# A change to a kernel

A Trainium2 kernel in raw Bass. Each change is traced through the code before it is run; then its result is given, and at the end why.

## The kernel

This version passes the check below. Parts that the changes do not touch are left out, as marked.

~~~python
from contextlib import ExitStack
import concourse.bass as bass
from concourse import mybir
F32 = mybir.dt.float32
BF16 = mybir.dt.bfloat16
I32 = mybir.dt.int32
I16 = mybir.dt.int16
ALU = mybir.AluOpType
ACT = mybir.ActivationFunctionType
AX_X = mybir.AxisListType.X
P = 128
HEADS = 8
PARTS = 3
WIN = P // PARTS
ROWS_W = WIN * PARTS
TILES = 4
ROWS = P * TILES
RING = 4
EPS = 1e-5
Z_EPS = 1e-6
CLIP = 5.0
ROUND = 1.5 * 2.0 ** 23
def graph_attention_then_sage_kernel(nc, x, src, dst, edge_attr_t, Wq, bq, Wk, bk, We, be, Wv, bv,
                                     Wl, bl, Wr, gamma, beta, out):
    N, D = x.shape
    E = src.shape[0]
    DH = D // HEADS
    KV = 2 * D
    KVQ = 3 * D
    MSG = D + HEADS
    NB = -(-(-(-E // ROWS)) // RING) * RING
    RINGS = NB // RING
    G = -(-N // ROWS)
    NT = G * TILES
    NPAD = G * ROWS
    FULL = N // P
    REST = N - FULL * P
    USED = -(-N // P)
    LASTB = NB - RING
    STRIDE = (RINGS - 2) // (G - 1)
    BPG = STRIDE * RING
    LATE = RING - 1
    QCH = NB // 4
    WHOLE = E // ROWS
    assert G % 2 == 1 and NB % 4 == 0 and QCH <= P and WHOLE > 3 * QCH and N + WIN <= NPAD and N < 2 ** 15
    assert RINGS - 2 == STRIDE * (G - 1)
    def start_of(b):
        return min(b * ROWS, E - ROWS) if isinstance(b, int) else b * ROWS
    def only_repeats(b):
        return isinstance(b, int) and repeated_partitions(b) == P
    def gathers(k, w, j):
        per_pass = sum(not only_repeats(b) for b in range(k, NB, RING))
        return (w * per_pass + j + 1) * (16 * TILES)
    def repeated_partitions(b):
        return min(max(b * ROWS - (E - ROWS), 0), ROWS) // TILES
    kv_tab = nc.dram_tensor("kv_tab", [NPAD, KV], F32, kind="Internal").ap()
    q_tab = nc.dram_tensor("q_tab", [NPAD * PARTS, D], BF16, kind="Internal").ap()
    rel_tab = nc.dram_tensor("rel_tab", [NB, ROWS], I16, kind="Internal").ap()
    h1_tab = nc.dram_tensor("h1_tab", [NPAD, D], F32, kind="Internal").ap()
    def node_rows(table, g):
        return table[bass.ds(g * ROWS, ROWS), :].rearrange("(t p) f -> p t f", p=P)
    def edges(vec, b):
        return vec[bass.ds(start_of(b), ROWS)]
    with ExitStack() as ctx:
        def sb(name, shape, dt=F32):
            return ctx.enter_context(nc.sbuf_tensor(name, shape, dt))
        def sem(name):
            return ctx.enter_context(nc.semaphore(name))
        x_sb = sb("x_sb", [P, NT, D])
        h_sb = sb("h_sb", [P, NT, D])
        acc = sb("acc", [MSG, NPAD])
# ... lines 72 to 74 left out
        zero = sb("zero", [P, 1])
        iota_w = sb("iota_w", [P, WIN])
        wkvq = sb("wkvq", [D + 1, KVQ])
        we = sb("we", [D + 1, D])
        wl_in = sb("wl_in", [D, D])
        wr_in = sb("wr_in", [D, D])
        wl = sb("wl", [D + 1, D + 1])
        wr = sb("wr", [D + 1, D])
        gamma_b = sb("gamma_b", [P, D])
        beta_b = sb("beta_b", [P, D])
        dst_rel0 = sb("dst_rel0", [P, NB, TILES])
        dst_rel = sb("dst_rel", [P, NB, TILES])
        row_node = sb("row_node", [P, 1])
        base_i = sb("base_i", [1, NB], I32)
        passes_i = sb("passes_i", [1, 1], I32)
        orderly_i = sb("orderly_i", [1, 1], I32)
        h_flat = h_sb[:, :, :].rearrange("p t f -> p (t f)")
        taken = [0]
        def setup_only(columns):
            taken[0] += columns
            return h_flat[:, taken[0] - columns:taken[0]]
        rel_f = setup_only(4 * ROWS).rearrange("q (c e) -> q c e", c=4)
        dst_nat = setup_only(4 * ROWS).bitcast(I32).rearrange("q (c e) -> q c e", c=4)
        rel_nat = setup_only(2 * ROWS).bitcast(I16).rearrange("q (c e) -> q c e", c=4)
        diag_mn, diag_mx = setup_only(NB), setup_only(NB)
        base_r, span_r = setup_only(NB)[0:1, :], setup_only(NB)[0:1, :]
        col_mn, col_mx = setup_only(4), setup_only(4)
        span_m = setup_only(1)[0:1, :]
        due_i = setup_only(G * BPG)[0:1, :].bitcast(I32)
        early = setup_only(NB)[0:1, :]
        early_m = setup_only(1)[0:1, :]
        third = setup_only(1)
        iota_p = setup_only(1)
        iota_pi = setup_only(1).bitcast(I32)
        iota_i = setup_only(WIN).bitcast(I32)
        kvg = sb("kvg", [P, RING, TILES * KV])
        kv_slot = [kvg[:, k, :].rearrange("p (t f) -> p t f", f=KV) for k in range(RING)]
        h1_slot = [kvg[:, k, 0:TILES * (D + 1)].rearrange("p (t f) -> p t f", f=D + 1) for k in range(RING)]
        idx = sb("idx", [P, RING, TILES], I32)
# ... lines 114 to 127 left out
        h_t = sb("h_t", [D + 1, 2, ROWS])
# ... lines 129 to 133 left out
        acc_stage = kv_out[:, 0, :, :].rearrange("p t f -> p (t f)")[:, 0:ROWS]
# ... lines 135 to 137 left out
        psum = ctx.enter_context(nc.psum_tensor("psum", [P, 8, 512], F32))
        bank = [psum[:, i, :] for i in range(8)]
        b_node, b_e, b_q, b_agg = bank[1], bank[2:4], bank[4:6], bank[6:8]
        b_own_t, b_neigh, b_own, b_first, b_sum, b_sum_sq = bank[0:6]
# ... lines 142 to 146 left out
        s_idx = [sem(f"s_idx{k}") for k in range(RING)]
# ... lines 148 to 150 left out
        s_kv = [sem(f"s_kv{k}") for k in range(RING)]
        s_idx1 = [sem(f"s_idx1{k}") for k in range(RING)]
        s_h1g = [sem(f"s_h1g{k}") for k in range(RING)]
        s_gate = sem("s_gate")
# ... lines 155 to 211 left out
        s_agg1 = sem("s_agg1")
        s_acc1 = sem("s_acc1")
# ... lines 214 to 216 left out
        s_own_ps = sem("s_own_ps")
        s_own_t = sem("s_own_t")
        s_fst = sem("s_fst")
# ... lines 220 to 236 left out
        CONSTS = 13
        PADDED, IOTAS, IDENTITY, ONE, ONE_ROWS, CLEARED = 1, 4, 6, 9, 13, 14
        X_FIRST, X_LOADS = 3, 4
        def passes(eng):
            eng.wait_ge(s_base, 1)
            return eng.value_load(passes_i[0:1, 0:1], min_val=1, max_val=N // WIN + 1)
        def base_of(eng, b, w):
            first = eng.value_load(base_i[0:1, bass.ds(b, 1)], min_val=0, max_val=N - 1)
            node = first + w * WIN
            return (node + (node > N) * (N - node)).with_bounds(min_val=0, max_val=N)
        def orderly(eng):
            eng.wait_ge(s_base, 1)
            return eng.value_load(orderly_i[0:1, 0:1], min_val=0, max_val=1)
        def edge_steps(eng, w, step, in_order=None, midway=(), behind=()):
            def one(b, k, j):
                step(b, k, w * NB + b, w * RINGS + j,
                     isinstance(b, int) and b == 0, isinstance(b, int) and b == NB - 1, j)
            def rings(g, i0, i1):
                with eng.Fori(i0, i1) as i:
                    j = i + (g * STRIDE + 1)
                    for k in range(RING):
                        one(j * RING + k, k, j)
            def between(stages, g):
                due = [(late, fn) for late, fn in stages if not (isinstance(g, int) and g < late)]
                if due:
                    with eng.If(in_order == 1):
                        for late, fn in due:
                            fn(g - late)
            def group_rings(g):
                if midway and not (isinstance(g, int) and g == 0):
                    rings(g, 0, STRIDE // 2)
                    between(midway, g)
                    rings(g, STRIDE // 2, STRIDE)
                else:
                    rings(g, 0, STRIDE)
                between(behind, g)
            latest = max([late for late, fn in list(midway) + list(behind)], default=0)
            for k in range(RING):
                one(k, k, 0)
            for g in range(latest):
                group_rings(g)
            with eng.Fori(latest, G - 1) as g:
                group_rings(g)
            between(midway, G - 1)
            for k in range(RING):
                one(LASTB + k, k, RINGS - 1)
        def other_groups(eng, in_order, stages):
            with eng.If(in_order == 0):
                with eng.Fori(0, G - 1) as g:
                    for left, fn in stages:
                        fn(g)
            most = max(left for left, fn in stages)
            first = [fn for left, fn in stages if most and not left]
            for fn in first:
                fn(G - 1)
            if most:
                with eng.If(in_order == 1):
                    for g in range(G - 1 - most, G - 1):
                        for left, fn in stages:
                            if g + left >= G - 1:
                                fn(g)
            for left, fn in stages:
                if fn not in first:
                    fn(G - 1)
        def added(g, turns):
            return turns * NB + 2 if turns is not None else g * BPG + (BPG + LATE + 2)
        def node_stages(eng, *stages):
# ... lines 304 to 306 left out
            def apart(s):
                for behind, fn in stages:
                    if 0 <= s - behind < G:
                        fn(s - behind, (s - behind) % 2, (s - behind) // 2)
# ... lines 311 to 318 left out
        def stores(k):
            return 16 * ((G + 1 - k) // 2 + 1)
        def used_rows(g, t):
            return min(max(N - g * ROWS - t * P, 0), P)
        def is_last(g):
            return isinstance(g, int) and g == G - 1
        def group(g):
            return bass.ds(g * TILES, TILES)
        block = ctx.enter_context(nc.Block())
        @block.sync
        def _(sp):
            for s, count in ((s_e, 2), (s_q, 2), (s_kq, RING), (s_kqe, 2), (s_msg, RING),
                             (s_agg, 2), (s_acc, 2), (s_agg1, RING), (s_acc1, 2), (s_sel1, 2),
                             (s_ht_ps, 2), (s_ht, 2), (s_kvq, 2), (s_kv_out, 2), (s_qrest, 2), (s_qlow, 2),
                             (s_kvst[0], 16), (s_kvst[1], 16), (s_qst[0], 16), (s_qst[1], 16),
                             (s_mt, 1), (s_hout, 1), (s_h1, 1), (s_h1st, 16),
                             (s_own_ps, 1), (s_own_t, 1), (s_lin, 1), (s_hh, 1), (s_stat, 1)):
                sp.sem_inc(s, count)
            sp.dma_start(dst_nat[0:QCH, 0:3, :],
                         dst[0:3 * QCH * ROWS].rearrange("(c q e) -> q c e", c=3, e=ROWS)).then_inc(s_dst_nat, 16)
            sp.dma_start(dst_nat[0:WHOLE - 3 * QCH, 3, :],
                         dst[3 * QCH * ROWS:WHOLE * ROWS].rearrange("(q e) -> q e", e=ROWS)).then_inc(s_dst_nat, 16)
            for b in range(WHOLE, NB):
                sp.dma_start(dst_nat[b - 3 * QCH:b - 3 * QCH + 1, 3, :],
                             edges(dst, b).rearrange("(a e) -> a e", a=1)).then_inc(s_dst_nat, 16)
            tile_rows = lambda t0, t1: x[t0 * P:t1 * P, :].rearrange("(t p) f -> p t f", p=P)
            sp.dma_start(x_sb[:, 0:X_FIRST * TILES, :], tile_rows(0, X_FIRST * TILES)).then_inc(s_x_first, 16)
            row = lambda v: v.rearrange("(a d) -> a d", a=1)
            for to, of in ((wkvq[0:D, KV:KVQ], Wq), (wkvq[D:D + 1, KV:KVQ], row(bq)),
                           (wkvq[0:D, 0:D], Wk), (wkvq[0:D, D:KV], Wv), (wkvq[D:D + 1, 0:D], row(bk)),
                           (wkvq[D:D + 1, D:KV], row(bv)), (wl_in[:, :], Wl), (wr_in[:, :], Wr),
                           (we[0:D, :], We), (we[D:D + 1, :], row(be)),
                           (wr[D:D + 1, :], row(bl)), (gamma_b[:, :], row(gamma).to_broadcast([P, D])),
                           (beta_b[:, :], row(beta).to_broadcast([P, D]))):
                sp.dma_start(to, of).then_inc(s_const, 16)
            chunk = -(-(FULL - X_FIRST * TILES) // X_LOADS)
            for t0 in range(X_FIRST * TILES, FULL, chunk):
                t1 = min(t0 + chunk, FULL)
                sp.dma_start(x_sb[:, t0:t1, :], tile_rows(t0, t1)).then_inc(s_x, 16)
            sp.wait_ge(s_pool, PADDED)
            sp.dma_start(x_sb[0:REST, FULL, :], x[FULL * P:N, :]).then_inc(s_x, 16)
            sp.wait_ge(s_rel, 1)
            sp.dma_start(rel_tab.rearrange("(c q) e -> q c e", c=4), rel_nat[0:QCH, :, :]).then_inc(s_relst, 16)
            def store_tables(g, k, j):
                sp.wait_ge(s_kv_out, g + 3)
                sp.dma_start(node_rows(kv_tab, g), kv_out[:, k, :, :]).then_inc(s_kvst[k], 16)
                sp.wait_ge(s_qlow, g + 3)
                sp.dma_start(q_tab[bass.ds(g * ROWS * PARTS, ROWS * PARTS), :]
                             .rearrange("(t p s) f -> p t (s f)", p=P, s=PARTS),
                             q_out[:, k, :, :, :].rearrange("p t s f -> p t (s f)")).then_inc(s_qst[k], 16)
            node_stages(sp, (0, store_tables))
            with sp.Fori(0, passes(sp)) as w:
                def load(b, k, n, turn, first, last, j):
                    sp.wait_ge(s_kq, n + 1)
                    sp.dma_start(idx[:, k, :], edges(src, b).rearrange("(p t) -> p t", t=TILES)).then_inc(s_idx[k], 16)
                    sp.wait_ge(s_msg, n + 1)
                    sp.dma_start(ea_t[0:D, k, :], edge_attr_t[:, bass.ds(start_of(b), ROWS)]).then_inc(s_ea[k], 16)
                    if first:
                        sp.wait_ge(s_relst, 16)
                        for i in range(2):
                            sp.wait_ge(s_qst[i], stores(i))
                    sp.dma_start(dst_row[:, k, :], rel_tab[bass.ds(b, 1), :]
                                 .to_broadcast([ROWS_W, ROWS])).then_inc(s_dstrow[k], 16)
                    sp.dma_start(q_win[:, k, :],
                                 q_tab[bass.ds(base_of(sp, b, w) * PARTS, ROWS_W), :]).then_inc(s_qwin[k], 16)
                edge_steps(sp, w, load)
            turns, in_order = passes(sp), orderly(sp)
            sp.wait_ge(s_msg, turns * NB + RING)
            sp.sem_inc(s_gate, 1)
            with sp.Fori(0, turns) as w:
                def load1(b, k, n, turn, first, last, j):
                    sp.wait_ge(s_agg1, n + 1)
                    sp.dma_start(idx[:, k, :], edges(src, b).rearrange("(p t) -> p t", t=TILES)).then_inc(s_idx1[k], 16)
                def load_own(g):
                    sp.wait_ge(s_h1st, 16 * (G + 1))
                    sp.wait_ge(s_own_ps, g + 1)
                    sp.sem_inc(s_gate, 1)
                    sp.dma_start(normed[:, 0, :, :], node_rows(h1_tab, g)).then_inc(s_own_ld, 16)
                edge_steps(sp, w, load1, in_order, behind=[(0, load_own)])
            other_groups(sp, in_order, [(0, load_own)])
            def store_out(g, k, j):
                sp.wait_ge(s_o, g + 1)
                if is_last(g):
                    for t in range(TILES):
                        rows = used_rows(g, t)
                        if rows:
                            at = g * ROWS + t * P
                            sp.dma_start(out[at:at + rows, :], h_sb[0:rows, g * TILES + t, :]).then_inc(s_out, 16)
                else:
                    sp.dma_start(node_rows(out, g), h_sb[:, group(g), :]).then_inc(s_out, 16)
# ... lines 409 to 411 left out
        def _(pool):
            def made(ins, count=[0]):
                ins.then_inc(s_pool, 1)
                count[0] += 1
                pool.wait_ge(s_pool, count[0])
            made(pool.memset(x_sb[:, FULL:NT, :], 0.0))
            made(pool.iota(iota_i[:, :], pattern=[[1, WIN]], base=0, channel_multiplier=0))
            made(pool.iota(due_i, pattern=[[ROWS, G], [0, BPG]], base=0, channel_multiplier=0))
            made(pool.iota(iota_pi[:, :], pattern=[[0, 1]], base=0, channel_multiplier=1))
# ... lines 421 to 423 left out
            made(pool.memset(ones[:, :], 1.0))
            made(pool.memset(eps[:, :], EPS))
            made(pool.memset(zero[:, :], 0.0))
            made(pool.memset(wl[:, :], 0.0))
            made(pool.memset(wl[D:D + 1, D:D + 1], 1.0))
            made(pool.memset(h_t[D:D + 1, :, :], 1.0))
            made(pool.memset(ea_t[D:D + 1, :, :], 1.0))
            made(pool.memset(acc[:, :], 0.0))
            def split_q(g, k, j):
                pool.wait_ge(s_qmid, g + 1)
                pool.sem_inc(s_gate, 1)
                pool.tensor_tensor(q_out[:, k, :, 2, :], q_rest[:, k, :, :], q_out[:, k, :, 1, :],
                                   ALU.subtract).then_inc(s_qlow, 1)
            node_stages(pool, (0, split_q))
            for k in range(2):
                pool.wait_ge(s_kvst[k], stores(k))
            with pool.Fori(0, passes(pool)) as w:
                def gather(b, k, n, turn, first, last, j):
                    pool.wait_ge(s_idx[k], (turn + 1) * 16)
                    pool.sem_inc(s_gate, 1)
                    pool.wait_ge(s_msg, n + 1)
                    pool.sem_inc(s_gate, 1)
                    if only_repeats(b):
                        return
                    for t in range(TILES):
                        pool.indirect_dma_start(
                            out=kv_slot[k][:, t, :], out_offset=None, in_=kv_tab[:, :],
                            in_offset=bass.IndirectOffsetOnAxis(ap=idx[:, k, t:t + 1], axis=0)).then_inc(s_kv[k], 16)
                edge_steps(pool, w, gather)
            pool.wait_ge(s_acc0, 1)
            for k in range(RING):
                pool.memset(h1_slot[k][:, :, D:D + 1], 1.0).then_inc(s_ones_col, 1)
                pool.wait_ge(s_ones_col, k + 1)
            pool.wait_ge(s_h1st, 16 * (G + 1))
            with pool.Fori(0, passes(pool)) as w:
                def gather1(b, k, n, turn, first, last, j):
                    pool.wait_ge(s_idx1[k], (turn + 1) * 16)
                    pool.sem_inc(s_gate, 1)
                    if only_repeats(b):
                        return
                    for t in range(TILES):
                        pool.indirect_dma_start(
                            out=h1_slot[k][:, t, 0:D], out_offset=None, in_=h1_tab[:, :],
                            in_offset=bass.IndirectOffsetOnAxis(ap=idx[:, k, t:t + 1], axis=0)).then_inc(s_h1g[k], 16)
                edge_steps(pool, w, gather1)
            pool.wait_ge(s_shift, 1)
            def shift(g, k, j):
                rows = h_sb[:, group(g), :]
                pool.wait_ge(s_scaled, g + 1)
                pool.sem_inc(s_gate, 1)
                pool.tensor_tensor(rows, rows, shift_b[:, :].unsqueeze(1).to_broadcast([P, TILES, D]),
                                   ALU.add).then_inc(s_shifted, 1)
            node_stages(pool, (0, shift))
        @block.tensor
        def _(pe):
            pe.wait_ge(s_pool, ONE_ROWS)
            pe.wait_ge(s_diag, 8)
            for c in range(4):
                part = slice(c * QCH, (c + 1) * QCH)
                pe.matmul(bank[2][0:1, part], ones[0:QCH, 0:1], diag_mn[0:QCH, part], start=True, stop=True)
                mm = pe.matmul(bank[3][0:1, part], ones[0:QCH, 0:1], diag_mx[0:QCH, part], start=True, stop=True)
            mm.then_inc(s_bc, 1)
            pe.wait_ge(s_rel_f, 4)
            for c in range(4):
                turned = rel_f[0:QCH, c, :].rearrange("q (p t) -> q t p", t=TILES)
                for t in range(TILES):
                    mm = pe.transpose(bank[4 + c][:, t * QCH:(t + 1) * QCH], turned[:, t, :], ident[0:QCH, 0:QCH])
            mm.then_inc(s_rel_t, 1)
            pe.wait_ge(s_const, 16 * CONSTS)
            pe.transpose(bank[0][0:D, 0:D], wl_in[:, :], ident[0:D, 0:D])
            pe.transpose(bank[0][0:D, P:P + D], wr_in[:, :], ident[0:D, 0:D]).then_inc(s_wt, 1)
            def turn_normed(g, k, j):
                pe.wait_ge(s_normed, g + 1)
                pe.wait_ge(s_kv_out, g + 1)
                pe.wait_ge(s_qrest, g + 1)
                for t in range(TILES):
                    mm = pe.transpose(node_banks[k][0:D, t, KVQ:KVQ + P], normed[:, k, t, :], ident[:, :])
                mm.then_inc(s_ht_ps, 1)
            def project(k, tiles):
                for t in tiles:
                    mm = pe.matmul(node_banks[k][:, t, 0:KVQ], h_t[:, k, t * P:(t + 1) * P], wkvq[:, :],
                                   start=True, stop=True)
                return mm
            def project_most(g, k, j):
                pe.wait_ge(s_ht, g + 3)
                project(k, range(TILES - 1))
            def project_last(g, k, j):
                project(k, [TILES - 1]).then_inc(s_kvq, 1)
# ... lines 512 to 516 left out
            pe.wait_ge(s_qrest, G + 2)
            turns, in_order = passes(pe), orderly(pe)
            def turn_sums(g):
                pe.wait_ge(s_mst, g + 1)
                pe.wait_ge(s_hout, g + 1)
                for t in range(TILES):
                    mm = pe.transpose(b_node[:, t * MSG:(t + 1) * MSG], acc_stage[0:MSG, t * P:(t + 1) * P],
                                      ident[0:MSG, 0:MSG])
                mm.then_inc(s_mt, 1)
            with pe.Fori(0, turns) as w:
                def aggregate(k, n):
                    pe.wait_ge(s_msg, n + 1 + RING)
                    pe.wait_ge(s_acc, n + 1)
                    for t in range(TILES):
                        mm = pe.matmul(b_agg[k % 2][0:MSG, 0:WIN], msg[:, k % 2, t, :], sel[:, k % 2, t, :],
                                       start=(t == 0), stop=(t == TILES - 1))
                    mm.then_inc(s_agg, 1)
                def step(b, k, n, turn, first, last, j):
                    edge = ea_t[:, k, :].rearrange("c (p t) -> c t p", t=TILES)
                    pe.wait_ge(s_ea[k], (turn + 1) * 16)
                    pe.wait_ge(s_kqe, n + 1)
                    for t in range(TILES):
                        mm = pe.matmul(b_e[k % 2][:, t * D:(t + 1) * D], edge[:, t, :], we[:, :],
                                       start=True, stop=True)
                    mm.then_inc(s_e, 1)
                    pe.wait_ge(s_qwin[k], (turn + 1) * 16)
                    pe.wait_ge(s_sel_t, n + 1)
                    pe.wait_ge(s_kq, n + RING - 1)
                    for t in range(TILES):
                        mm = pe.matmul(b_q[k % 2][:, t * D:(t + 1) * D], sel_t[:, k % 2, t, :], q_win[:, k, :],
                                       start=True, stop=True)
                    mm.then_inc(s_q, 1)
                    if not first:
                        aggregate((k - 1) % RING, n - 1)
                    if last:
                        aggregate(k, n)
                edge_steps(pe, w, step, in_order, midway=[(1, turn_sums)])
            other_groups(pe, in_order, [(0, turn_sums)])
            def products(g):
                pe.wait_ge(s_own_ld, g * 16 + 16)
                pe.wait_ge(s_own_t, g + 1)
                for t in range(TILES):
                    mm = pe.transpose(b_own_t[0:D, t * P:(t + 1) * P], normed[:, 0, t, :], ident[:, :])
                mm.then_inc(s_own_ps, 1)
                pe.wait_ge(s_own_t, g + 2)
                pe.wait_ge(s_hh, g + 1)
                for t in range(TILES):
                    pe.matmul(b_own[:, t * D:(t + 1) * D], h_t[:, 0, t * P:(t + 1) * P], wr[:, :], start=True, stop=True)
                pe.wait_ge(s_fst, g + 1)
                for t in range(TILES):
                    mm = pe.matmul(b_neigh[:, t * (D + 1):(t + 1) * (D + 1)], acc_stage[0:D + 1, t * P:(t + 1) * P], wl[:, :],
                                   start=True, stop=True)
                mm.then_inc(s_lin, 1)
                if not is_last(g):
                    with pe.If(g == 0):
                        pe.wait_ge(s_hh, 2)
                        pe.matmul(b_first[:, 0:TILES * D], ones[:, :], h_sb[:, group(0), :], start=True,
                                  stop=True).then_inc(s_first, 1)
                pe.wait_ge(s_hc, g + 1)
                pe.wait_ge(s_fsq, g + 1)
                if is_last(g):
                    for t in range(TILES):
                        rows = used_rows(g, t)
                        if rows:
                            at = slice(t * D, (t + 1) * D)
                            pe.matmul(b_sum[:, at], ones[0:rows, :], h_sb[0:rows, g * TILES + t, :],
                                      start=False, stop=True, skip_group_check=True)
                            mm = pe.matmul(b_sum_sq[:, at], ones[0:rows, :], node_squares[0:rows, t, :],
                                           start=False, stop=True, skip_group_check=True)
                else:
                    pe.matmul(b_sum[:, 0:TILES * D], ones[:, :], h_sb[:, group(g), :],
                              start=False, stop=False, skip_group_check=True)
                    mm = pe.matmul(b_sum_sq[:, 0:TILES * D], ones[:, :], node_squares, start=False, stop=False,
                                   skip_group_check=True)
                mm.then_inc(s_stat, 1)
            pe.wait_ge(s_ones_col, RING)
            pe.wait_ge(s_zero_ps, 1)
            with pe.Fori(0, turns) as w:
                def step1(b, k, n, turn, first, last, j):
                    if not only_repeats(b):
                        pe.wait_ge(s_h1g[k], gathers(k, w, j))
                    pe.wait_ge(s_sel1, n + 3)
                    pe.wait_ge(s_acc1, n + 1)
                    for t in range(TILES):
                        mm = pe.matmul(b_agg[k % 2][0:D + 1, 0:WIN], h1_slot[k][:, t, :], sel[:, k % 2, t, :],
                                       start=(t == 0), stop=(t == TILES - 1))
                    mm.then_inc(s_agg1, 1)
                edge_steps(pe, w, step1, in_order, behind=[(0, products)])
            other_groups(pe, in_order, [(0, products)])
        @block.scalar
        def _(act):
            def deviation(k):
                return nc.scalar.activation(node_sq[:, k, :], node_sq[:, k, :], ACT.Sqrt, bias=eps[:, 0:1], scale=1.0 / D)
            act.wait_ge(s_const, 16 * CONSTS)
            nc.scalar.mul(wkvq[:, KV:KVQ], wkvq[:, KV:KVQ], float(DH) ** -0.5).then_inc(s_wq, 1)
            act.wait_ge(s_pool, ONE)
            def root(g, k, j):
                act.wait_ge(s_sqsum, g + 1)
                deviation(k).then_inc(s_std, 1)
            def parts_out(g, k, j):
                act.wait_ge(s_kvq, g + 3)
                act.wait_ge(s_qst[k], (j + 1) * 16)
                act.wait_ge(s_kvst[k], (j + 1) * 16)
                nc.scalar.copy(q_out[:, k, :, 0, :], node_banks[k][:, :, KV:KVQ])
                nc.scalar.copy(kv_out[:, k, :, :], node_banks[k][:, :, 0:KV]).then_inc(s_kv_out, 1)
            def square(g, k, j):
                act.wait_ge(s_cent, g + 1)
                nc.scalar.activation(squares[:, k, :, :], centred[:, k, :, :], ACT.Square).then_inc(s_sq, 1)
            def cut_off(g, k, j):
                act.wait_ge(s_ht_ps, g + 3)
                act.wait_ge(s_kvq, g + 1)
                nc.scalar.activation(h_t[0:D, k, :].rearrange("f (t p) -> f t p", p=P),
                                     node_banks[k][0:D, :, KVQ:KVQ + P], ACT.Relu).then_inc(s_ht, 1)
            def second_part(g, k, j):
                act.wait_ge(s_qrest, g + 3)
                nc.scalar.copy(q_out[:, k, :, 1, :], q_rest[:, k, :, :]).then_inc(s_qmid, 1)
            node_stages(act, (1, root), (3, parts_out), (0, square), (3, second_part), (1, cut_off))
            turns, in_order = passes(act), orderly(act)
            def stage_sums(g, turns=None):
                columns = acc[:, bass.ds(g * ROWS, ROWS)]
                act.wait_ge(s_acc, added(g, turns))
                act.wait_ge(s_mt, g + 1)
                act.sem_inc(s_gate, 1)
                nc.scalar.copy(acc_stage[0:MSG, :], columns).then_inc(s_mst, 1)
                act.wait_ge(s_mst, g + 1)
                act.sem_inc(s_gate, 1)
                nc.scalar.copy(columns, zero[0:MSG, :].to_broadcast([MSG, ROWS])).then_inc(s_clear, 1)
            def normalise(g):
                act.wait_ge(s_msq_step, g * 2 + 2)
                deviation(0).then_inc(s_mstd, 1)
                act.wait_ge(s_mrstd, g + 1)
                act.wait_ge(s_h1st, g * 16 + 16)
                for t in range(TILES):
                    made = nc.scalar.activation(normed[:, 0, t, :], centred[:, 0, t, :], ACT.Relu, scale=node_r[:, 0, t:t + 1])
                made.then_inc(s_h1, 1)
                act.wait_ge(s_h1, g + 2)
                nc.scalar.dma_start(node_rows(h1_tab, g), normed[:, 0, :, :]).then_inc(s_h1st, 16)
            with act.Fori(0, turns) as w:
                def step(b, k, n, turn, first, last, j):
                    act.wait_ge(s_clip, n + 1)
                    act.wait_ge(s_agg, n + 1)
                    nc.scalar.activation(msg[:, k % 2, :, D:MSG], score[:, :].rearrange("p (t h) -> p t h", h=HEADS),
                                         ACT.Exp).then_inc(s_exp, 1)
                edge_steps(act, w, step, in_order, midway=[(2, normalise)], behind=[(0, stage_sums)])
            other_groups(act, in_order, [(0, lambda g: stage_sums(g, turns)), (1, normalise)])
            def second_layer(g, turns=None):
                act.wait_ge(s_own_ps, g + 2)
                act.wait_ge(s_lin, g + 1)
                nc.scalar.copy(h_t[0:D, 0, :], b_own_t[0:D, :]).then_inc(s_own_t, 1)
                act.wait_ge(s_acc1, added(g, turns))
                act.sem_inc(s_gate, 1)
                nc.scalar.copy(acc_stage[0:D + 1, :], acc[0:D + 1, bass.ds(g * ROWS, ROWS)]).then_inc(s_fst, 1)
                act.wait_ge(s_hc, g + 1)
                act.wait_ge(s_stat, g + 1)
                act.sem_inc(s_gate, 1)
                nc.scalar.activation(node_squares, h_sb[:, group(g), :], ACT.Square).then_inc(s_fsq, 1)
            with act.Fori(0, turns) as w:
                edge_steps(act, w, lambda b, k, n, turn, first, last, j: None, in_order, behind=[(0, second_layer)])
            other_groups(act, in_order, [(0, lambda g: second_layer(g, turns))])
            act.wait_ge(s_var, 1)
            nc.scalar.activation(scale_b[:, :], scale_b[:, :], ACT.Sqrt, bias=eps[:, 0:1]).then_inc(s_bstd, 1)
        @block.vector
        def _(dve):
            def per_node(v):
                return v.unsqueeze(2).to_broadcast([P, TILES, D])
            def per_feature(v):
                return v.unsqueeze(1).to_broadcast([P, TILES, D])
            def counted(s_step, before):
                count = [0]
                def step(ins):
                    count[0] += 1
                    ins.then_inc(s_step, 1)
                    dve.wait_ge(s_step, before + count[0])
                return step
            def spread(rows, k, own_step, done):
                own_step(nc.vector.reduce_sum(node_sum[:, k, :], rows, AX_X))
                dve.sem_inc(s_gate, 1)
                nc.vector.scalar_tensor_tensor(out=centred[:, k, :, :], in0=per_node(node_sum[:, k, :]), scalar=-1.0 / D,
                                               in1=rows, op0=ALU.mult, op1=ALU.add).then_inc(done, 1)
            step = counted(s_win_step, 0)
            dve.wait_ge(s_dst_nat, 16 * (2 + NB - WHOLE))
            step(nc.vector.tensor_reduce(col_mn[0:QCH, :], dst_nat[0:QCH, :, :], AX_X, ALU.min))
            step(nc.vector.tensor_reduce(col_mx[0:QCH, :], dst_nat[0:QCH, :, :], AX_X, ALU.max))
# ... lines 700 to 709 left out
            step(nc.vector.tensor_copy(iota_p, iota_pi))
            step(nc.vector.tensor_scalar(third, iota_p, (PARTS - 1) / 2.0, 1.0 / PARTS, ALU.subtract, ALU.mult))
            step(nc.vector.tensor_scalar(third, third, ROUND, None, ALU.add))
            step(nc.vector.tensor_scalar(row_node[:, :], third, ROUND, -float(WIN), ALU.subtract, ALU.add))
            nc.vector.tensor_copy(iota_w[:, :], iota_i[:, :])
            dve.wait_ge(s_bc, 1)
            step(nc.vector.tensor_copy(base_r, bank[2][0:1, 0:NB]))
            step(nc.vector.tensor_tensor(span_r, bank[3][0:1, 0:NB], base_r, ALU.subtract))
            step(nc.vector.tensor_reduce(span_m, span_r, AX_X, ALU.max))
            step(nc.vector.tensor_scalar(span_m, span_m, (WIN - 1) / 2.0, 1.0 / WIN, ALU.subtract, ALU.mult))
            step(nc.vector.tensor_scalar(span_m, span_m, ROUND, None, ALU.add))
            step(nc.vector.tensor_scalar(span_m, span_m, ROUND, 1.0, ALU.subtract, ALU.add))
            step(nc.vector.tensor_copy(passes_i[0:1, :], span_m))
            step(nc.vector.tensor_tensor(early[:, LATE:NB], due_i[:, 0:NB - LATE], base_r[:, LATE:NB], ALU.is_gt))
            step(nc.vector.tensor_reduce(early_m, early[:, LATE:NB], AX_X, ALU.max))
            step(nc.vector.tensor_tensor(early_m, early_m, span_m, ALU.add))
            nc.vector.tensor_scalar(orderly_i[0:1, :], early_m, 1.0, None, ALU.is_equal)
# ... lines 727 to 739 left out
            nc.vector.tensor_copy(wl[0:D, 0:D], bank[0][0:D, 0:D])
            nc.vector.tensor_copy(wr[0:D, :], bank[0][0:D, P:P + D]).then_inc(s_wt_sb, 1)
            def sum_squares(g, k, j):
                dve.wait_ge(s_sq, g + 1)
                nc.vector.reduce_sum(node_sq[:, k, :], squares[:, k, :, :], AX_X).then_inc(s_sqsum, 1)
            def centre(g, k, j):
                if isinstance(g, int) and g == 0:
                    dve.wait_ge(s_x_first, 16)
                if isinstance(g, int) and g == X_FIRST:
                    dve.wait_ge(s_x, 16 * (X_LOADS + 1))
                spread(x_sb[:, group(g), :], k, counted(s_sum_step, g), s_cent)
            def scale(g, k, j):
                dve.wait_ge(s_std, g + 1)
                counted(s_rstd_step, g)(nc.vector.reciprocal(node_r[:, k, :], node_sq[:, k, :]))
                dve.wait_ge(s_ht_ps, g + 1)
                nc.vector.tensor_tensor(normed[:, k, :, :], centred[:, k, :, :], per_node(node_r[:, k, :]),
                                        ALU.mult).then_inc(s_normed, 1)
            def rest_of_q(g, k, j):
                dve.wait_ge(s_kv_out, g + 3)
                dve.wait_ge(s_qlow, g + 1)
                nc.vector.tensor_tensor(q_rest[:, k, :, :], node_banks[k][:, :, KV:KVQ], q_out[:, k, :, 0, :],
                                        ALU.subtract).then_inc(s_qrest, 1)
            node_stages(dve, (1, sum_squares), (0, centre), (1, scale), (3, rest_of_q))
            def move_windows(done, w, turned):
                nc.vector.tensor_scalar(dst_rel[:, :, :], dst_rel[:, :, :], float(WIN), None,
                                        ALU.subtract).then_inc(done, 1)
                if turned:
                    nc.vector.tensor_scalar(row_node[:, :], row_node[:, :], float(WIN), None, ALU.add).then_inc(done, 1)
                dve.wait_ge(done, (w + 1) * (2 if turned else 1))
            def select(b, k):
                return nc.vector.tensor_tensor(
                    sel[:, k % 2, :, :], iota_w[:, :].unsqueeze(1).to_broadcast([P, TILES, WIN]),
                    dst_rel[:, bass.ds(b, 1), :].rearrange("p a t -> p (a t)").unsqueeze(2).to_broadcast([P, TILES, WIN]),
                    ALU.is_equal)
            def add_sums(b, k, w, n, rows, s_from, credit, s_done):
                at = acc[0:rows, bass.ds(base_of(dve, b, w), WIN)]
                dve.wait_ge(s_from, n + 1 + credit)
                dve.wait_ge(s_done, n + 2)
                dve.sem_inc(s_gate, 1)
                nc.vector.tensor_tensor(at, at, b_agg[k % 2][0:rows, 0:WIN], ALU.add).then_inc(s_done, 1)
            dve.wait_ge(s_pool, CLEARED)
            turns, in_order = passes(dve), orderly(dve)
            def add_means(g):
                sums = b_node[:, 0:TILES * MSG].rearrange("p (t f) -> p t f", f=MSG)
# ... lines 784 to 792 left out
                dve.wait_ge(s_hout, g + 2)
                dve.sem_inc(s_gate, 1)
                nc.vector.tensor_tensor(rows, rows, h_out[:, 0, :, :], ALU.add).then_inc(s_res, 1)
            def centre1(g):
                rows = x_sb[:, group(g), :]
                dve.wait_ge(s_res, g + 1)
                dve.wait_ge(s_h1, g + 1)
                dve.sem_inc(s_gate, 1)
                spread(rows, 0, counted(s_msum_step, g), s_mcent)
                dve.wait_ge(s_mcent, g + 1)
                own_step = counted(s_msq_step, g * 2)
                own_step(nc.vector.tensor_tensor(node_squares, centred[:, 0, :, :], centred[:, 0, :, :], ALU.mult))
                nc.vector.reduce_sum(node_sq[:, 0, :], node_squares, AX_X).then_inc(s_msq_step, 1)
            def factors(g):
                dve.wait_ge(s_mstd, g + 1)
                nc.vector.reciprocal(node_r[:, 0, :], node_sq[:, 0, :]).then_inc(s_mrstd, 1)
            with dve.Fori(0, turns) as w:
                move_windows(s_pass, w, True)
                def select_t(b, k, n, turn):
                    dve.wait_ge(s_dstrow[k], (turn + 1) * 16)
                    dve.wait_ge(s_q, n + 1)
                    nc.vector.tensor_scalar(sel_t[:, k % 2, :, :], dst_row[:, k, :].rearrange("w (p t) -> w t p", t=TILES),
                                            row_node[0:ROWS_W, 0:1], None, ALU.is_equal).then_inc(s_sel_t, 1)
                def step(b, k, n, turn, first, last, j):
                    if first:
                        select_t(b, k, n, turn)
                    heads = lambda v: v.rearrange("p t (h d) -> p t h d", h=HEADS)
                    p3 = prod[:, :].rearrange("p (t f) -> p t f", f=D)
                    if not only_repeats(b):
                        dve.wait_ge(s_kv[k], gathers(k, w, j))
                    dve.wait_ge(s_q, n + 3)
                    nc.vector.tensor_tensor(p3, kv_slot[k][:, :, 0:D], b_q[k % 2][:, 0:TILES * D]
                                            .rearrange("p (t f) -> p t f", f=D), ALU.mult).then_inc(s_kq, 1)
                    if not last:
                        select_t(b + 1, (k + 1) % RING, n + 1, turn + (k + 1) // RING)
                    dve.wait_ge(s_e, n + 3)
                    dve.wait_ge(s_kq, n + 1 + RING)
                    nc.vector.tensor_tensor(prod[:, :], prod[:, :], b_e[k % 2][:, 0:TILES * D], ALU.mult).then_inc(s_kqe, 1)
                    dve.wait_ge(s_agg, n + 1)
                    dve.sem_inc(s_gate, 1)
                    select(b, k)
                    dve.wait_ge(s_kqe, n + 3)
                    nc.vector.reduce_sum(score[:, :], prod[:, :].rearrange("p (g d) -> p g d", d=DH), AX_X).then_inc(s_dot, 1)
                    if not first:
                        add_sums(b - 1, (k - 1) % RING, w, n - 1, MSG, s_agg, 2, s_acc)
                    dve.wait_ge(s_dot, n + 1)
                    nc.vector.tensor_scalar(score[:, :], score[:, :], -CLIP, CLIP, ALU.max, ALU.min).then_inc(s_clip, 1)
                    dve.wait_ge(s_exp, n + 1)
# ... lines 841 to 845 left out
                edge_steps(dve, w, step, in_order, midway=[(1, add_means), (2, factors)], behind=[(1, centre1)])
            dve.wait_ge(s_acc, turns * NB + 2)
            nc.vector.tensor_copy(dst_rel[:, :, :], dst_rel0[:, :, :]).then_inc(s_acc0, 1)
            other_groups(dve, in_order, [(0, add_means), (1, centre1), (1, factors)])
            def second_layer(g):
                rows = h_sb[:, group(g), :]
                products = b_neigh[:, 0:TILES * (D + 1)].rearrange("p (t f) -> p t f", f=D + 1)
                own_step = counted(s_deg_step, g * 2)
                dve.wait_ge(s_lin, g + 2)
                own_step(nc.vector.tensor_scalar(node_sum[:, 0, :].unsqueeze(2), products[:, :, D:D + 1], 1.0, None, ALU.max))
                own_step(nc.vector.reciprocal(node_r[:, 0, :], node_sum[:, 0, :]))
                nc.vector.tensor_tensor(centred[:, 0, :, :], products[:, :, 0:D], per_node(node_r[:, 0, :]),
                                        ALU.mult).then_inc(s_neigh, 1)
                dve.wait_ge(s_neigh, g + 1)
                dve.sem_inc(s_gate, 1)
                nc.vector.tensor_tensor(rows, b_own[:, 0:TILES * D].rearrange("p (t f) -> p t f", f=D), centred[:, 0, :, :],
                                        ALU.add).then_inc(s_hh, 1)
                if not is_last(g):
                    with dve.If(g == 0):
                        first_step = counted(s_first_step, 0)
                        dve.wait_ge(s_first, 1)
                        first_step(nc.vector.reduce_sum(first_mean[:, :], over_tiles(b_first), AX_X))
                        first_step(nc.vector.tensor_scalar(first_mean[:, :], first_mean[:, :], 1.0 / ROWS, None, ALU.mult))
                dve.wait_ge(s_hh, g + 2)
                dve.sem_inc(s_gate, 1)
                nc.vector.tensor_tensor(rows, rows, per_feature(first_mean[:, :]), ALU.subtract).then_inc(s_hc, 1)
            def over_tiles(sums):
                return sums[:, 0:TILES * D].rearrange("p (t f) -> p f t", f=D)
            nc.vector.memset(b_sum[:, 0:TILES * D], 0.0)
            nc.vector.memset(b_sum_sq[:, 0:TILES * D], 0.0).then_inc(s_zero_ps, 1)
            dve.wait_ge(s_clear, G)
            with dve.Fori(0, turns) as w:
                move_windows(s_pass1, w, False)
                def step1(b, k, n, turn, first, last, j):
                    dve.wait_ge(s_agg1, n + 3)
                    dve.sem_inc(s_gate, 1)
                    select(b, k).then_inc(s_sel1, 1)
                    if not first:
                        add_sums(b - 1, (k - 1) % RING, w, n - 1, D + 1, s_agg1, RING, s_acc1)
                    if last:
                        add_sums(b, k, w, n, D + 1, s_agg1, RING, s_acc1)
# ... lines 887 to 902 left out
            def scale_h(g, k, j):
                rows = h_sb[:, group(g), :]
                nc.vector.tensor_tensor(rows, rows, per_feature(scale_b[:, :]), ALU.mult).then_inc(s_scaled, 1)
            def finish(g, k, j):
                rows = h_sb[:, group(g), :]
                dve.wait_ge(s_shifted, g + 1)
                dve.sem_inc(s_gate, 1)
                nc.vector.scalar_tensor_tensor(out=rows, in0=rows, scalar=0.0, in1=x_sb[:, group(g), :],
                                               op0=ALU.max, op1=ALU.add).then_inc(s_o, 1)
            node_stages(dve, (0, scale_h), (2, finish))
_INS = ['x', 'src', 'dst', 'edge_attr_96', 'L0_gnn_Wq', 'L0_gnn_bq', 'L0_gnn_Wk', 'L0_gnn_bk', 'L0_gnn_We', 'L0_gnn_be',
        'L0_gnn_Wv', 'L0_gnn_bv', 'L1_gnn_Wl', 'L1_gnn_bl', 'L1_gnn_Wr', 'L1_gnn_gamma', 'L1_gnn_beta']
def kernel(**inputs):
# ... lines 916 to 921 left out
    for name in _INS:
# ... lines 923 to 925 left out
        args.append(nc.dram_tensor(f"in_{name}_dram", a.shape, _mybir.dt.from_np(a.dtype), kind="ExternalInput").ap())
    out = nc.dram_tensor("out_0_dram", arrays["in_x_dram"].shape, _mybir.dt.float32, kind="ExternalOutput").ap()
# ... lines 928 to 931 left out
~~~

## The check

Each version is built for the chip and then run in the instruction-level simulator with its race detector on. The run must end, and the outputs must be finite and agree with the reference within bounds. A version can fail by a data race, a semaphore race, a deadlock, NaN or inf, wrong values, a read of memory that it has not written, or a refusal by the build. The simulator fills memory that was never written with NaN and refuses most reads of bytes that still belong to an earlier tile.

## Change 1, to the kernel above

~~~diff
--- before.py
+++ after.py
@@ -11,7 +11,7 @@
 P = 128
 HEADS = 8
 PARTS = 3
-WIN = P // PARTS
+WIN = 17
 ROWS_W = WIN * PARTS
 TILES = 4
 ROWS = P * TILES
~~~

### Trace

1. The single hunk sets `WIN = 17` in place of `P // PARTS` = 42. Derived: `ROWS_W` = 51 (was 126), `iota_w` and `iota_i` widths, `b_agg[...][.., 0:WIN]`, `base_of`, `row_node`, `move_windows`, the `span_m` arithmetic, the bound `N // WIN + 1`, and the trip count `passes`. No semaphore, bank or statement is added.

2. Does the pass count still floor correctly? `span_m` becomes (span - 8)/17, rounded by `ROUND`, plus 1. Span 0 gives -0.47, rounding to 0, so 1 pass; 16 gives 0.47, 1 pass; 17 gives 0.53, 2 passes; 41 gives 1.94, 3 passes. No tie occurs. A block that fitted one window of 42 may now need three passes.

3. Do the row numbers still agree with the query table? `third` is floor(p/3), from `PARTS`, unaffected. `row_node` starts at floor(p/3) - 17, and `move_windows` adds 17 before each pass: pass 0 has 0..16 on partitions 0..50, pass 2 has 34..50. The load takes 51 rows at `base*3`, so partition p holds node base + floor(p/3), part p%3. They agree.

4. Can a window leave a table? `base_of` clamps node to N; the last row is 3N+50 and the last `acc` column N+16. The assertion `N + WIN <= NPAD` is looser now than at 42. A clamped window has no edge whose true relative number lies in it, so it adds zeros.

5. Are the operands legal? Query matmul: K = 51 at partition 0, M = 128, N = D. Aggregate: N = 17 columns in one bank, start on t=0. The layer-2 lhsT is the F32 `h1_slot`, and `sel` is its moving partner; 17 words keep element alignment. `row_node[0:ROWS_W, 0:1]` has 51 lanes. Buffers only shrink. Declarations of `sel`, `q_win` and `dst_row` are left out, as is the start of `dst_rel0`; nothing printed fixes 42.

6. Is a sum over several passes right? An edge outside the window gets a zero `sel_t` column, so its score is finite, and a zero `sel` row removes its message. Each edge is selected in exactly one pass. Means are taken only after `added(g, turns)` = turns*NB + 2.

7. Do the rings survive the pass boundary? n = w*NB + b runs on: w=1, b=0 gives n=NB. SP waits `s_msg` NB+1, initial RING=4, so block NB-4 is finished. `turn` = RINGS gives `s_ea[0]` 16*(RINGS+1). DVE runs `select_t` again at `first`; PE does `aggregate(k, n)` at `last`, so nothing is carried over. In layer 2, `s_agg1` n+3 with initial 4 frees the `sel` slot, and `add_sums` is drained at `last`. The end of layer 1's DVE step is left out.

8. Does `move_windows` overwrite a live operand? It changes `dst_rel` and `row_node` on DVE after the previous pass's selects, several waits later (`s_kqe`, `s_dot`, `s_exp` in layer 1; `s_agg1` in layer 2), then waits `done` at (w+1)*2 or w+1. The next select follows that wait.

9. With passes above 1, `orderly_i` is 0, since `early_m + span_m` exceeds 1. Can the `other_groups` branch deadlock? Group 0: ACT `stage_sums` needs `s_acc` total and `s_mt` 1 (initial 1); PE `turn_sums` needs `s_mst`, `s_hout` 1; DVE `add_means`, `centre1`; ACT `normalise` needs `s_msq_step` 2; DVE `factors`; ACT stores. Group 1 follows alike, and the tail runs G-1 once. Layer 2: `load_own`, `products` and both `second_layer`s pair through `s_own_ps`, `s_own_t`, `s_hh`, `s_fst`. The chain advances. `add_means` is partly left out.

10. Is `idx` safe between passes? A real gather is awaited by DVE through `s_kv` before `s_kq`, so SP's next load is ordered. A block with `only_repeats` has no such chain: its `idx` load is awaited by Pool alone, while SP's next-pass load waits `s_kq`. The Trainium skill states that DMAs of one queue are not ordered in completion, so two loads could share `s_idx[k]`. This needs E to leave wholly repeated blocks, and E is not printed. The layer-1 to layer-2 `idx` reload has the same gap in memory order at one pass; that does not settle the shared-semaphore case, which stays possible.

11. Weighing: arithmetic, bounds and both drains hold. The riskiest new access is the second-pass `idx` reload, closed for gathered blocks by `sp.wait_ge(s_kq, n + 1)`; wholly repeated blocks leave a conditional B or C. No certain fault emerges, so a pass is forecast.

Verdict before the run: it passes the check (chance of passing: 70 in 100).

### Result

The version failed with a data race.

~~~text
RaceCondition: Single-core race (core 0)
WRITE(idx) without proper synchronization with prior op WRITE(idx) that updates s_idx13 to 1568, but this WRITE only waited on s_idx13 >= 1552. Both are SDMA packets (numbered per (queue, engine) ring, over the whole run, in the order their producers registered them): prior is packets on HWDGE queue of SP (qSPDynamicHW) engines 0,1,2,3,4,5,6,7,8,9,10,11,12,13,14,15 (#5166 on engine 0); current is packets on HWDGE queue of SP (qSPDynamicHW) engines 0,1,2,3,4,5,6,7,8,9,10,11,12,13,14,15 (#5170 on engine 0): same ring (engine 0), but no packet from #5166 up to (not including) #5170 carries DMB or [cut]
Prior Instruction I-836 :  SP DMACopy wait:S[s_agg1]>=R[SP_tmp_833] out=[dt.int32@idx_set+12:[[16, 128], [1, 4]]] in=[dt.int32@in_src_dram_set+199488:[[4, 128], [1, 4]]] queue=qSPDynamicHW mode=Copy oob_is_err=True cce_op=AluOpType.bypass single_packet=False ant_dge_precooked=True  update:S[s_idx13]+=16
Current Instruction I-736 :  SP DMACopy wait:S[s_agg1]>=R[SP_tmp_733] out=[dt.int32@idx_set+12:[[16, 128], [1, 4]]] in=[dt.int32@in_src_dram_set+1536:[[4, 128], [1, 4]]] queue=qSPDynamicHW mode=Copy oob_is_err=True cce_op=AluOpType.bypass single_packet=False ant_dge_precooked=True  update:S[s_idx13]+=16
~~~

## Trying a fix

Step 10 found the mechanism; the message shows its layer-2 form. Prior I-836 loads repeated block 391 (offset 199488), raising s_idx13 to 98*16 = 1568; current I-736 loads next-pass block 3 (1536), knowing only 1552. PE must await s_idx1[k] before s_agg1. Layer 1 likely orders this through s_ea.

~~~diff
--- before.py
+++ after.py
@@ -596,4 +596,6 @@
                     if not only_repeats(b):
                         pe.wait_ge(s_h1g[k], gathers(k, w, j))
+                    else:
+                        pe.wait_ge(s_idx1[k], (turn + 1) * 16)
                     pe.wait_ge(s_sel1, n + 3)
                     pe.wait_ge(s_acc1, n + 1)
~~~

PE now waits for s_idx1[3] at 1568 before block 391's aggregate. SP's next-pass wait for s_agg1 at NB+4, with its initial 4, counts that aggregate, so both idx writes and their increments become ordered. No cycle arises: SP issues block 391's load after an aggregate four blocks earlier. The first failure may hide a later fault in layer 2 or its group chain, but printed counts agree there. Chance of passing: 85 in 100.

The patched version passed the check.

The pass confirms that block 391's load had to be ordered before the slot's reload; that layer 1 is safe through `s_ea` remains likely, not tested alone, and the patched version was not run on a chip. It cures the fault, and gives up the overlap of that unread load with PE's last aggregate. "PE must await" is too strong: SP could wait for `s_idx1[k]` itself before the reload, or skip the load, with Pool's waits on `s_idx1[k]` recounted.

## Why change 1 failed

The Trainium skill's DMA page gives the rule: on one ring a later data descriptor may finish its write before an earlier one, so two writes of `idx[:, k, :]` need a completion that is waited for. With one pass, layer 2 never reloads the slot after its last block; WIN 17 evidently brought a second pass. A chip may thus keep stale indices and gather wrong rows, though the window is small (not run).

The trace in hindsight. Step 10 found the mechanism: the index load of an `only_repeats` block is "awaited by Pool alone". It then followed it in layer 1, through `s_kq`, and set it aside because E is not printed. The guard `if only_repeats(b): return` in both gathers was a strong hint that such a block exists.

Layer 1 is likely covered: after `idx`, SP issues `ea_t` on the same queue, PE waits `s_ea[k]`, and the DMA page says a semaphore write lands after that engine's earlier writes. The handover to layer 2, called "the same gap", is likely covered likewise by `sp.wait_ge(s_msg, turns * NB + RING)`. In layer 2, the loads that `load1` issues between block 391 and the reload are those of blocks 0 to 2 of the next pass, which `s_agg1` at 396 does not await, and step 7 checked only the `sel` slot and the `add_sums` drain there. Tracing `sp.wait_ge(s_agg1, n + 1)` back through `step1` would have shown that PE awaits no load for such a block. The shared-semaphore worry about `s_idx[k]` has likely the same answer as layer 1's memory order: the later increment is ordered after those that Pool's wait counted. The patched version leaves those lines as they were. Step 11 then weighed the unresolved race as a pass.

To carry over. When a change can add passes over a ring of buffers, check for each DMA load whose consumer is skipped that its completion still reaches the engine that reloads the slot, through its own semaphore or through a later increment ordered after it, in every layer separately.
